# A change to a kernel

A Trainium2 kernel in raw Bass. Each change is traced through the code before it is run; then its result is given, and at the end why.

## The inputs

From the reference program:

~~~python
kernel_name = 'mk_conv_preact_d2_conv_nchw64_r2_425499'
~~~

The reference program's inputs, by name, type and shape:

~~~text
x: float32 [16, 32, 128, 128]
L0_conv_att_w1: float32 [17, 32]
L0_conv_bn_gamma: float32 [17]
L0_conv_bn_beta: float32 [17]
L0_conv_att_w2: float32 [4, 17]
L0_conv_weight: float32 [4, 32, 1, 3, 3]
L0_conv_conv1_w: float32 [32, 32]
L0_conv_conv1_b: float32 [32]
L1_conv_w_hidden: float32 [192, 32]
L1_conv_w_dw: float32 [192, 1, 3, 3]
L1_conv_norm_w: float32 [64]
L1_conv_norm_b: float32 [64]
L1_conv_w_out: float32 [32, 64]
~~~

## The kernel

This version passes the check below. Parts that the changes do not touch are left out, as marked.

~~~python
from contextlib import ExitStack
from itertools import islice
import numpy as np
import concourse.bass as bass
from concourse import mybir
EPS = 1e-5
TEMPERATURE = 30.0
X_SCALE = 256.0
TINY = 1e-30
TABLES = {"tables": (("identity", 128), ("inverse", 64), ("w_out", 64)),
          "weights": (("quarter_mean", 128), ("eye", 32), ("w1", 128), ("w2", 4), ("dyn_w", 36), ("conv1", 32),
                      ("conv1_b", 1), ("gamma", 1), ("beta", 1), ("hidden_qk", 32), ("dw_qk", 9), ("hidden_v", 32),
                      ("dw_v", 9), ("norm_w", 1), ("norm_b", 1))}
def constants():
    p = np.arange(128)
    same_channel = (p[:, None] % 32 == p[None, :] % 32).astype(np.float32)
    out = {"identity": np.eye(128, dtype=np.float32), "quarter_mean": same_channel / 4}
    out["eye"] = np.tile(np.eye(32, dtype=np.float32), (4, 1))
    u, v = np.meshgrid(np.arange(8), np.arange(8), indexing="ij")
    u, v = u.ravel(), v.ravel()
    spectra = np.zeros((9, 3, 64, 10, 10), np.float64)
    for dy in range(3):
# ... lines 23 to 29 left out
    row, tap = np.divmod(np.arange(72), 9)
# ... lines 31 to 33 left out
    out["inverse"] = (np.concatenate([np.cos(a) + np.sin(a), np.sin(a) - np.cos(a)]) / 64).astype(np.float32)
    return out
def build(nc, t, out):
    f32, f16 = mybir.dt.float32, mybir.dt.float16
    ALU, ACT, X_AXIS = mybir.AluOpType, mybir.ActivationFunctionType, mybir.AxisListType.X
    x = t["x"]
    NB, C, H, W = x.shape
    PIX = H * W
    Q = 4
    QPIX = PIX // Q
    NCH = QPIX // 512
    WP = W + 2
    HALF = H // 2 + 2
    BAND = H // Q + 2
    WIN = 100
    LAST = 2 * NB - 1
    def dram(name, shape, dt):
        return nc.dram_tensor(name, shape, dt, kind="Internal").ap()
# ... lines 52 to 54 left out
    with ctx:
        def sb(name, cols, dt=f32, rows=128):
            return ctx.enter_context(nc.sbuf_tensor(name, [rows, cols], dt))[:, :]
        banks = [ctx.enter_context(nc.psum_tensor(f"bank{i}", [128, 512], f32))[:, :] for i in range(8)]
        def semaphore(name):
            return ctx.enter_context(nc.semaphore(name))
        def positive(value):
            return not isinstance(value, int) or value > 0
        s_small_in = semaphore("small_in")
        s_x_in = [semaphore(f"x_in{s}") for s in range(3)]
        s_x2_out = [semaphore(f"x2_out{s}") for s in range(3)]
        s_pads_stored = semaphore("pads_stored")
        s_xn_out = semaphore("xn_out")
        s_transforms_in = semaphore("transforms_in")
        s_xs_in = [semaphore(f"xs_in{s}") for s in range(2)]
        s_res_in = semaphore("res_in")
        s_out_stored = semaphore("out_stored")
        s_x_edges = semaphore("x_edges")
        s_pads_zero = semaphore("pads_zero")
        s_pool_consts = semaphore("pool_consts")
        s_win_room = semaphore("win_room")
        s_prep = semaphore("prep")
        s_prep_qk = semaphore("prep_qk")
        s_prep_v = semaphore("prep_v")
        s_qk_t = semaphore("qk_t")
        s_v_t = semaphore("v_t")
        s_hidden_hi = semaphore("hidden_hi")
        s_v_hi = semaphore("v_hi")
        s_low_qk = semaphore("low_qk")
        s_low_parts = semaphore("low_parts")
        s_taps_mm = semaphore("taps_mm")
        s_taps = semaphore("taps")
        s_g_mm = semaphore("g_mm")
        s_g_ready = semaphore("g_ready")
        s_st = {k: semaphore(f"st{k}") for k in (1, 2)}
        s_mv = semaphore("mv")
        s_mean_mm = semaphore("mean_mm")
        s_dev = semaphore("dev")
        s_dev_sq = semaphore("dev_sq")
        s_varq = semaphore("varq")
        s_var_mm = semaphore("var_mm")
        s_ve = semaphore("ve")
        s_rstd = semaphore("rstd")
        s_neg_mean = semaphore("neg_mean")
        s_centred = semaphore("centred")
        s_halo_zero = semaphore("halo_zero")
        s_shift1 = semaphore("shift1")
        s_quarter_xn = semaphore("quarter_xn")
        s_pooled_mm = semaphore("pooled_mm")
        s_pooled = semaphore("pooled")
        s_hid_mm = semaphore("hid_mm")
        s_hid = semaphore("hid")
        s_hid_relu = semaphore("hid_relu")
        s_logit_mm = semaphore("logit_mm")
        s_neg_max = semaphore("neg_max")
        s_neg_max_t = semaphore("neg_max_t")
        s_gate_exp = semaphore("gate_exp")
        s_gate_den = semaphore("gate_den")
        s_gate = semaphore("gate")
        s_chan_scale = semaphore("chan_scale")
        s_exps = semaphore("exps")
        s_exp_inv = semaphore("exp_inv")
        s_att = semaphore("att")
        s_att_mm = semaphore("att_mm")
        s_att_all = semaphore("att_all")
        s_agg = semaphore("agg")
        s_taps_w = semaphore("taps_w")
        s_conv_w = semaphore("conv_w")
        s_conv_mm = semaphore("conv_mm")
        s_x2_ready = semaphore("x2_ready")
        s_scale2 = semaphore("scale2")
        s_shift2 = semaphore("shift2")
        s_xh_ready = semaphore("xh_ready")
        s_x2n_ready = semaphore("x2n_ready")
        s_xl_ready = semaphore("xl_ready")
        s_win_ready = semaphore("win_ready")
        s_hidden_mm = semaphore("hidden_mm")
        s_h_ready = semaphore("h_ready")
        s_q_mm = semaphore("q_mm")
        s_q_copied = semaphore("q_copied")
        s_k_mm = semaphore("k_mm")
        s_prod_ready = semaphore("prod_ready")
        s_inverse_mm = semaphore("inverse_mm")
        s_y_ready = semaphore("y_ready")
        s_part_sums = semaphore("part_sums")
        s_sums = semaphore("sums")
        s_neg_mu = semaphore("neg_mu")
        s_y_centred = semaphore("y_centred")
        s_squared = semaphore("squared")
        s_sq_sums = semaphore("sq_sums")
        s_var_eps = semaphore("var_eps")
        s_root = semaphore("root")
        s_y_norm = semaphore("y_norm")
        s_turned = semaphore("turned")
        s_t_copied = semaphore("t_copied")
        s_v_mm = semaphore("v_mm")
        s_gated = semaphore("gated")
        s_project_mm = semaphore("project_mm")
        s_res_done = semaphore("res_done")
        def at(ap, offset, *dims):
            return bass.AP(tensor=ap.tensor, offset=ap.offset + offset, ap=[ap.ap[0]] + [list(d) for d in dims])
        v_banks = [banks[5], banks[7], banks[3]]
        taps_banks = [banks[5], banks[6]]
        WORDS = 53200
        arena = sb("arena", WORDS)
        top = [0]
        def take(cols, dt=f32):
            words = cols if dt == f32 else (cols + 1) // 2
            a = arena[:, top[0]:top[0] + words]
            top[0] += words
            assert top[0] <= WORDS, top[0]
            return a if dt == f32 else a.bitcast(dt)
# ... lines 167 to 172 left out
        small = {}
# ... lines 174 to 179 left out
        tiny = {n: take(c) for n, c in (("v_scale", 1), ("v_shift", 1), ("part_sums", 64), ("neg_mu", 64),
                                        ("sq_sums", 16), ("var_eps", 16), ("rstd", 16))}
# ... lines 182 to 203 left out
        hwin = take(128 * 128)
        Y = take(64 * 64)
        q_sb = [take(512) for _ in range(4)]
        prod = [take(512) for _ in range(2)]
        squares = take(1024)
# ... lines 209 to 213 left out
        G_q = take(64 * 64)
        G_k = take(64 * 128)
        win = [take(1632, f16) for _ in range(2)]
        block = ctx.enter_context(nc.Block())
        def image(b):
            return b if 0 <= b < NB else None
        def psum_of(t, r):
            return banks[r] if t == 0 else banks[(4, 5, 6, 0)[r]]
        PIECES = ((0, 0), (0, 1), (0, 2), (0, 3), (1, 3), (1, 0), (1, 1), (1, 2))
# ... lines 223 to 315 left out
        def _(pool):
# ... lines 317 to 342 left out
            def roots(u):
                for p in range(8):
                    pool.wait_ge(s_var_eps, 8 * u + p + 1)
                    slot = slice(8 * (p % 2), 8 * (p % 2) + 8)
                    pool.tensor_tensor(tiny["rstd"][:, slot], tiny["var_eps"][:, slot], powers, ALU.pow).then_inc(s_root, 1)
                    pool.wait_ge(s_root, 8 * u + p + 1)
# ... lines 349 to 351 left out
        def _(pe):
# ... lines 353 to 390 left out
            TAPS = ((0, 1), (0, 0), (0, 2), (1, 0), (1, 2), (2, 0), (2, 2), (1, 1), (2, 1))
# ... lines 392 to 432 left out
            t_bank, f_bank, i_bank = banks[4], banks[6], banks[7]
            def hidden_group(u, g, ring):
                if g % 4 == 0:
                    pe.wait_ge(s_win_ready, 8 * u + g // 4 + 1)
                if g < 2 and positive(16 * u):
                    pe.wait_ge(s_q_copied, 16 * u)
                if ring == 4 and g == 1:
                    pe.wait_ge(s_x2_ready, NCH * NB)
                if positive(32 * u + g + 1 - ring):
                    pe.wait_ge(s_h_ready, 32 * u + g + 1 - ring)
                w = win[g // 4 % 2]
                for i in range(4):
                    first = (4 * (g % 4) + i) * WIN
                    for low, high in ((0, 64), (64, WIN)):
                        mm = pe.matmul(banks[g % ring][low:high, 128 * i:128 * i + 128], w[:, first + low:first + high], hidden_w,
                                       start=True, stop=True)
                mm.then_inc(s_hidden_mm, 1)
            def v_chunk(u, half, k, jr, groups, between):
                chunk = 2 * k + jr
                if chunk == 1:
                    pe.wait_ge(s_y_ready, 8 * (u + 1))
                if chunk > 2:
                    pe.wait_ge(s_gated, 8 * u + chunk - 2)
                for tap in range(9):
                    dy, dx = tap // 3, tap % 3
                    for s in range(2):
                        row = 8 * (2 * s + jr) + dy
                        mm = pe.matmul(v_banks[chunk % 3][64 * s:64 * s + 64, :], v_w[:, 64 * tap:64 * tap + 64],
                                       at(xs[half], row * WP + 32 * k + dx, [32 * WP, 2], [WP, 8], [1, 32]),
                                       start=tap == 0, stop=tap == 8)
                    if (tap + 1) * groups // 9 > tap * groups // 9:
                        between()
                mm.then_inc(s_v_mm, 1)
            def turn(u, k, jr):
                pe.wait_ge(s_y_norm, 8 * u + 2 * k + jr + 1)
                if k + jr > 0:
                    pe.wait_ge(s_t_copied, 8 * u + 2 * k + jr)
                for i in range(4):
                    tr = pe.transpose(t_bank[:, 128 * i:128 * i + 128],
                                      at(Y, 8 * k + 4 * jr + i, [32, 128]), ident)
                tr.then_inc(s_turned, 1)
            def project(u, k):
                if k > 0:
                    pe.wait_ge(s_res_done, 4 * u + k)
                for jr in range(2):
                    pe.wait_ge(s_gated, 8 * u + 2 * k + jr + 1)
                    mm = pe.matmul(f_bank[64 * jr:64 * jr + 64, :], small["w_out"], gated[jr], start=True, stop=True)
                mm.then_inc(s_project_mm, 1)
            def front(u, half, tail):
                groups = iter(range(32 if u is not None else 0))
                def hidden(n=1):
                    for g in islice(groups, n):
                        hidden_group(u, g, 4 if tail is None else 3)
                if tail is None:
                    hidden(8)
                    beside(NB, 5)
                    hidden(8)
                    beside(NB, 7)
                    hidden(16)
                    return
                v_half = 1 - half
                v_chunk(tail, v_half, 0, 0, 6, hidden)
                v_chunk(tail, v_half, 0, 1, 6, hidden)
                turn(tail, 0, 0)
                v_chunk(tail, v_half, 1, 0, 4, hidden)
                turn(tail, 0, 1)
                hidden(1)
                for k in range(1, 4):
                    v_chunk(tail, v_half, k, 1, 3, hidden)
                    project(tail, k - 1)
                    turn(tail, k, 0)
                    if k < 3:
                        v_chunk(tail, v_half, k + 1, 0, 3, hidden)
                    if k < 3 or u is None:
                        turn(tail, k, 1)
            def spectral(u, tail):
                def inverse(n):
                    pe.wait_ge(s_prod_ready, 16 * u + n + 1)
                    if n % 2 == 0:
                        if positive(8 * u + n // 2):
                            pe.wait_ge(s_y_ready, 8 * u + n // 2)
                    if n == 0 and tail is not None:
                        pe.wait_ge(s_gated, 8 * u)
                    for lam in range(2):
                        mm = pe.matmul(i_bank[64 * lam:64 * lam + 64, 256 * (n % 2):256 * (n % 2) + 256], small["inverse"],
                                       at(prod[n % 2], 64 * lam, [128, 4], [1, 64]), start=True, stop=True)
                    mm.then_inc(s_inverse_mm, 1)
                pe.wait_ge(s_h_ready, 32 * (u + 1))
                for n in range(16):
                    if positive(16 * u + n - 1):
                        pe.wait_ge(s_q_copied, 16 * u + n - 1)
                    for i in range(4):
                        ch = 4 * n + i
                        half = i % 2
                        mm = pe.matmul(banks[n % 2][64 * half:64 * half + 64, 128 * (i // 2):128 * (i // 2) + 128],
                                       G_q[0:WIN, 64 * ch:64 * ch + 64], hwin[0:WIN, 128 * ch:128 * ch + 128], start=True, stop=True)
                    mm.then_inc(s_q_mm, 1)
                    if n == 0 and tail is not None:
                        turn(tail, 3, 1)
                    if positive(16 * u + n - 1):
                        pe.wait_ge(s_prod_ready, 16 * u + n - 1)
                    for i in range(4):
                        ch = 4 * n + i
                        mm = pe.matmul(banks[2 + n % 2][:, 128 * i:128 * i + 128], G_k[0:WIN, 128 * ch:128 * ch + 128],
                                       hwin[0:WIN, 128 * (64 + ch):128 * (64 + ch) + 128], start=True, stop=True)
                    mm.then_inc(s_k_mm, 1)
                    if n == 1 and tail is not None:
                        project(tail, 3)
                    if n > 0:
                        inverse(n - 1)
                inverse(15)
            front(0, 0, None)
            spectral(0, None)
            with pe.Fori(0, NB - 1) as b:
                for half in (1, 0):
                    u = 2 * b + 2 - half
                    front(u, half, u - 1)
                    spectral(u, u - 1)
            front(LAST, 1, LAST - 1)
            spectral(LAST, LAST - 1)
# ... lines 553 to 555 left out
        def _(act):
# ... lines 557 to 563 left out
            def evacuate(b, k):
                if k == 0 and b > 2:
                    act.wait_ge(s_xl_ready, 4 * (b - 2))
                t, r = PIECES[k]
                act.wait_ge(s_conv_mm, NCH * b + (r + 1 if t == 0 else 8))
                act.activation(x2[b % 3][:, columns(k)], psum_of(t, r), ACT.Identity, bias=tiny[f"x2_bias{b % 2}"]).then_inc(s_x2_ready, 1)
# ... lines 570 to 580 left out
            def high(b, i):
                if b is not None:
                    rows = slice(16 * i, 16 * i + 16)
                    act.wait_ge(s_x2n_ready, 2 * b + 1 + i)
                    if b == 0:
                        act.wait_ge(s_pads_stored, 32)
                    if b > 0:
                        act.wait_ge(s_xn_out, 128 * b)
                    act.activation(xh.rearrange("p (h w) -> p h w", w=WP)[:, rows, 1:W + 1],
                                   x2[b % 3].rearrange("p (h w) -> p h w", w=W)[:, rows, :], ACT.Copy).then_inc(s_xh_ready, 1)
# ... lines 591 to 634 left out
            Y_sq = Y.rearrange("p (s c j) -> p s c j", s=2, j=32)
            def windows_out(u, g, ring):
                pr, k = g // 4, g % 4
                first = 64 * (pr // 4) + 32 * (pr // 2 % 2) + 8 * k + 4 * (pr % 2)
                act.wait_ge(s_hidden_mm, 32 * u + g + 1)
                act.activation(h_rows[0:WIN, :, first:first + 4],
                               banks[g % ring][0:WIN, :].rearrange("p (i c) -> p c i", i=4), ACT.Copy).then_inc(s_h_ready, 1)
            def square(u, p):
                act.wait_ge(s_y_centred, 8 * u + p + 1)
                if p > 1:
                    act.wait_ge(s_sq_sums, 8 * u + p - 1)
                act.activation(squares[:, 512 * (p % 2):512 * (p % 2) + 512].rearrange("p (s c j) -> p s c j", s=2, j=4),
                               Y_sq[:, :, :, 4 * p:4 * p + 4], ACT.Square).then_inc(s_squared, 1)
            def turned_out(u, k, jr):
                act.wait_ge(s_turned, 8 * u + 2 * k + jr + 1)
                if k > 0:
                    act.wait_ge(s_project_mm, 4 * u + k)
                for lam in range(2):
                    ins = act.activation(at(gated[jr], 256 * lam, [32, 8], [8, 4], [1, 8]),
                                         at(banks[4], 64 * lam, [8, 8], [128, 4], [1, 8]), ACT.Identity,
                                         bias=tiny["v_shift"], scale=tiny["v_scale"])
                ins.then_inc(s_t_copied, 1)
            def front(u, tail):
                groups = iter(range(32 if u is not None else 0))
                def some(n):
                    for g in islice(groups, n):
                        windows_out(u, g, 4 if tail is None else 3)
                if tail is None:
                    some(8)
                    high(NB - 2, 0)
                    high(NB - 2, 1)
                    some(8)
                    norm(NB - 1, 0)
                    norm(NB - 1, 1)
                    some(16)
                    high(NB - 1, 0)
                    high(NB - 1, 1)
                    act.wait_ge(s_xl_ready, 4 * NB)
                    return
                some(4)
                square(tail, 0)
                some(1)
                square(tail, 1)
                some(4)
                square(tail, 2)
                for p, groups_before in enumerate((3, 4, 4, 3, 3, 3, 3)):
                    some(groups_before)
                    turned_out(tail, p // 2, p % 2)
                    if p + 3 < 8:
                        square(tail, p + 3)
                if u is None:
                    turned_out(tail, 3, 1)
            def spectral(u, tail):
                if tail is not None:
                    turned_out(tail, 3, 1)
                for n in range(16):
                    if n % 2 == 1 and n >= 3:
                        inverse_out(u, n // 2 - 1)
                    act.wait_ge(s_q_mm, 16 * u + n + 1)
                    if positive(16 * u + n - 3):
                        act.wait_ge(s_prod_ready, 16 * u + n - 3)
                    for half in range(2):
                        src = banks[n % 2][64 * half:64 * half + 64, 0:256].rearrange("p (i j) -> p i j", i=2)
                        for to in range(2):
                            ins = act.activation(at(q_sb[n % 4][64 * to:64 * to + 64, :], 128 * half, [256, 2], [1, 128]), src, ACT.Copy)
                    ins.then_inc(s_q_copied, 1)
                inverse_out(u, 7)
            def inverse_out(u, e):
                act.wait_ge(s_inverse_mm, 16 * u + 2 * e + 2)
                act.activation(Y_out[:, 8 * e:8 * e + 8, :, :], banks[7].rearrange("p (c s j) -> p c s j", s=2, j=32),
                               ACT.Copy).then_inc(s_y_ready, 1)
# ... lines 706 to 717 left out
        def _(dve):
            T = tiny
# ... lines 720 to 758 left out
            dve.tensor_scalar(T["v_scale"], small["norm_w"], T["v_back"], None, ALU.mult)
            dve.tensor_scalar(T["v_shift"], small["norm_b"], T["v_back"], None, ALU.mult)
# ... lines 761 to 770 left out
            def first_stats(b, pieces):
                if b is not None:
                    dve.wait_ge(s_x_in[b % 3], 64 * (b // 3 + 1))
                    for k in pieces:
                        dve.bn_stats(st1[:, 6 * k:6 * k + 6], xq[b % 3][:, W + 512 * k:W + 512 * k + 512]).then_inc(s_st[1], 1)
# ... lines 776 to 780 left out
            def low(b, i):
                if b is not None:
                    dve.wait_ge(s_xh_ready, 2 * b + 1 + i // 2)
                    rows = slice(8 * i, 8 * i + 8)
                    padded = lambda a: a.rearrange("p (h w) -> p h w", w=WP)[:, rows, 1:W + 1]
                    dve.tensor_tensor(padded(xl), x2[b % 3].rearrange("p (h w) -> p h w", w=W)[:, rows, :], padded(xh),
                                      ALU.subtract).then_inc(s_xl_ready, 1)
# ... lines 788 to 901 left out
            sq4 = [squares[:, 512 * i:512 * i + 512].rearrange("p (s c j) -> p s c j", s=2, j=4) for i in range(2)]
            by_chan = lambda a: a.rearrange("p s c j -> p s j c")
            over = lambda a: a.rearrange("p (s j) -> p s j", s=2).unsqueeze(2).broadcast_to([128, 2, 64, 4])
            pair = lambda a: a.rearrange("p (s j) -> p s j", s=2)
            def window(u, half, r, b=None):
                if positive(32 * u + 4 * (r - 1)):
                    dve.wait_ge(s_hidden_mm, 32 * u + 4 * (r - 1))
                if r == 0:
                    dve.wait_ge(s_xs_in[half], 64 * (b + 1))
                dve.tensor_copy(win[r % 2][:, 0:16 * WIN].rearrange("p (j y x) -> p j y x", y=10, x=10),
                                     at(xs[half], 8 * r * WP, [8, 16], [WP, 10], [1, 10])).then_inc(s_win_ready, 1)
            def channel_sums(u, i):
                dve.wait_ge(s_y_ready, 8 * u + 2 * i + 2)
                part = T["neg_mu"] if i == 0 else T["part_sums"]
                dve.tensor_reduce(pair(part), by_chan(Y4[:, :, 16 * i:16 * i + 16, :]), X_AXIS, ALU.add).then_inc(s_part_sums, 1)
                dve.wait_ge(s_part_sums, 4 * u + i + 1)
                if i > 0:
                    dve.tensor_tensor(T["neg_mu"], T["neg_mu"], T["part_sums"], ALU.add).then_inc(s_sums, 1)
                    dve.wait_ge(s_sums, 3 * u + i)
            def negative_mean(u):
                channel_sums(u, 3)
                dve.tensor_scalar(T["neg_mu"], T["neg_mu"], -1.0 / 64, None, ALU.mult).then_inc(s_neg_mu, 1)
                dve.wait_ge(s_neg_mu, u + 1)
            def centre(u, p):
                piece = Y4[:, :, :, 4 * p:4 * p + 4]
                neg_mu = pair(T["neg_mu"])[:, :, 4 * p:4 * p + 4].unsqueeze(2).broadcast_to([128, 2, 64, 4])
                dve.tensor_tensor(piece, piece, neg_mu, ALU.add).then_inc(s_y_centred, 1)
            def variance(u, p):
                dve.wait_ge(s_squared, 8 * u + p + 1)
                slot = slice(8 * (p % 2), 8 * (p % 2) + 8)
                dve.tensor_reduce(pair(T["sq_sums"][:, slot]), by_chan(sq4[p % 2]), X_AXIS, ALU.add).then_inc(s_sq_sums, 1)
                dve.wait_ge(s_sq_sums, 8 * u + p + 1)
                dve.tensor_scalar(T["var_eps"][:, slot], T["sq_sums"][:, slot], 1.0 / 64, EPS, ALU.mult, ALU.add).then_inc(s_var_eps, 1)
            def scale(u, p):
                piece = Y4[:, :, :, 4 * p:4 * p + 4]
                dve.wait_ge(s_root, 8 * u + p + 1)
                dve.wait_ge(s_y_centred, 8 * u + p + 1)
                slot = slice(8 * (p % 2), 8 * (p % 2) + 8)
                dve.tensor_tensor(piece, piece, over(T["rstd"][:, slot]), ALU.mult).then_inc(s_y_norm, 1)
            def gate(u, k, jr):
                dve.wait_ge(s_t_copied, 8 * u + 2 * k + jr + 1)
                dve.wait_ge(s_v_mm, 8 * u + 2 * k + jr + 1)
                dve.tensor_tensor(gated[jr], gated[jr], v_banks[(2 * k + jr) % 3], ALU.mult).then_inc(s_gated, 1)
            def residual(u, k):
                dve.wait_ge(s_project_mm, 4 * u + k + 1)
                if k == 0:
                    dve.wait_ge(s_res_in, 64 * (u + 1))
                piece = at(res, 32 * k, [1024, 2], [W, 8], [1, 32])
                dve.tensor_tensor(piece, banks[6].rearrange("p (l r w) -> p l r w", l=2, r=8), piece, ALU.add).then_inc(s_res_done, 1)
            def front(u, half, tail):
                rows = iter(range(2, 8) if u is not None else ())
                def windows(n=1):
                    for r in islice(rows, n):
                        window(u, half, r)
                if tail is None:
                    second_stats(NB - 1, range(4, NCH))
                    aggregate(NB + 2, NB - 1, None)
                    windows(2)
                    quarter_variance(NB + 2, None)
                    low(NB - 2, 0)
                    low(NB - 2, 1)
                    variance_eps(NB + 2)
                    shifts(NB + 2, NB - 1, None)
                    low(NB - 2, 2)
                    low(NB - 2, 3)
                    windows(4)
                    for i in range(4):
                        low(NB - 1, i)
                    return
                negative_mean(tail)
                centre(tail, 0)
                centre(tail, 1)
                windows()
                variance(tail, 0)
                centre(tail, 2)
                windows()
                variance(tail, 1)
                scale(tail, 0)
                for p in range(8):
                    if p + 3 < 8:
                        centre(tail, p + 3)
                    if p + 2 < 8:
                        variance(tail, p + 2)
                    if p + 1 < 8:
                        scale(tail, p + 1)
                    if p in (0, 1, 2, 4):
                        windows()
                    if p < 7 or u is None:
                        gate(tail, p // 2, p % 2)
                    if p in (2, 4, 6):
                        residual(tail, p // 2 - 1)
            def spectral(u, tail, nxt):
                if tail is not None:
                    gate(tail, 3, 1)
                for n in range(16):
                    dve.wait_ge(s_q_copied, 16 * u + n + 1)
                    dve.wait_ge(s_k_mm, 16 * u + n + 1)
                    if positive(16 * u + n - 1):
                        dve.wait_ge(s_inverse_mm, 16 * u + n - 1)
                    dve.tensor_tensor(prod[n % 2], banks[2 + n % 2], q_sb[n % 4], ALU.mult).then_inc(s_prod_ready, 1)
                    if n == 1 and tail is not None:
                        residual(tail, 3)
                    if nxt is not None and n in (8, 11):
                        window(nxt[0], nxt[1], (n - 8) // 3, nxt[2])
                    if n in (5, 9, 13):
                        channel_sums(u, (n - 5) // 4)
# ... lines 1008 to 1011 left out
            spectral(0, None, (1, 1, 0))
# ... lines 1013 to 1021 left out
def kernel(**inputs):
# ... lines 1023 to 1025 left out
    def padded(v, rows):
        return np.pad(v, ((0, rows - v.shape[0]), (0, 0)))
    def column(v):
        return v.reshape(-1, 1)
    hidden, dw = a["L1_conv_w_hidden"], a["L1_conv_w_dw"].reshape(192, 9)
    w_out = a["L1_conv_w_out"].T
    zero = np.zeros_like(w_out)
    dyn = a["L0_conv_weight"].reshape(4, 32, 3, 3)
    arrays = {
# ... lines 1035 to 1037 left out
        "dyn_w": np.tile(dyn.transpose(1, 0, 2, 3).reshape(32, 36), (4, 1)),
        "conv1": np.tile(a["L0_conv_conv1_w"].T, (4, 1)),
        "conv1_b": np.tile(column(a["L0_conv_conv1_b"]), (4, 1)),
# ... lines 1041 to 1043 left out
        "hidden_v": np.tile(hidden[128:], (2, 1)), "dw_v": np.tile(dw[128:], (2, 1)),
        "norm_w": np.tile(column(a["L1_conv_norm_w"]), (2, 1)), "norm_b": np.tile(column(a["L1_conv_norm_b"]), (2, 1)),
# ... lines 1046 to 1052 left out
    t = {n: nc.dram_tensor(f"{n}_in", v.shape, mybir.dt.from_np(v.dtype), kind="ExternalInput").ap() for n, v in arrays.items()}
    out = nc.dram_tensor("out", a["x"].shape, mybir.dt.float32, kind="ExternalOutput").ap()
# ... lines 1055 to 1058 left out
~~~

## The check

Each version is built for the chip and then run in the instruction-level simulator with its race detector on. The run must end, and the outputs must be finite and agree with the reference within bounds. A version can fail by a data race, a semaphore race, a deadlock, NaN or inf, wrong values, a read of memory that it has not written, or a refusal by the build. The simulator fills memory that was never written with NaN and refuses most reads of bytes that still belong to an earlier tile.

## Change 1, to the kernel above

~~~diff
--- before.py
+++ after.py
@@ -7,7 +7,7 @@
 TEMPERATURE = 30.0
 X_SCALE = 256.0
 TINY = 1e-30
-TABLES = {"tables": (("identity", 128), ("inverse", 64), ("w_out", 64)),
+TABLES = {"tables": (("identity", 128), ("inverse", 128), ("w_out", 64)),
           "weights": (("quarter_mean", 128), ("eye", 32), ("w1", 128), ("w2", 4), ("dyn_w", 36), ("conv1", 32),
                       ("conv1_b", 1), ("gamma", 1), ("beta", 1), ("hidden_qk", 32), ("dw_qk", 9), ("hidden_v", 32),
                       ("dw_v", 9), ("norm_w", 1), ("norm_b", 1))}
@@ -31,7 +31,8 @@
     out["tap_rows"] = np.pad((tap == np.arange(9)[:, None]).astype(np.float32), ((0, 0), (0, 56)))
     out["row_mask"] = np.pad(np.repeat(row[:, None] == np.arange(8), 64, axis=1), ((0, 24), (0, 0))).astype(np.float32)
     a = 2 * np.pi * ((u[:, None] * u[None, :] + v[:, None] * v[None, :]) % 8) / 8
-    out["inverse"] = (np.concatenate([np.cos(a) + np.sin(a), np.sin(a) - np.cos(a)]) / 64).astype(np.float32)
+    both = np.concatenate([np.cos(a) + np.sin(a), np.sin(a) - np.cos(a)], axis=1) / 64
+    out["inverse"] = np.tile(both, (2, 1)).astype(np.float32)
     return out
 def build(nc, t, out):
     f32, f16 = mybir.dt.float32, mybir.dt.float16
@@ -136,12 +137,9 @@
         s_prod_ready = semaphore("prod_ready")
         s_inverse_mm = semaphore("inverse_mm")
         s_y_ready = semaphore("y_ready")
-        s_part_sums = semaphore("part_sums")
-        s_sums = semaphore("sums")
-        s_neg_mu = semaphore("neg_mu")
+        s_pixel_stats = semaphore("pixel_stats")
+        s_pixel_mean = semaphore("pixel_mean")
         s_y_centred = semaphore("y_centred")
-        s_squared = semaphore("squared")
-        s_sq_sums = semaphore("sq_sums")
         s_var_eps = semaphore("var_eps")
         s_root = semaphore("root")
         s_y_norm = semaphore("y_norm")
@@ -153,7 +151,9 @@
         s_res_done = semaphore("res_done")
         def at(ap, offset, *dims):
             return bass.AP(tensor=ap.tensor, offset=ap.offset + offset, ap=[ap.ap[0]] + [list(d) for d in dims])
-        v_banks = [banks[5], banks[7], banks[3]]
+        v_banks = [banks[3], banks[5], banks[7]]
+        k_banks = [banks[2], banks[3], banks[4]]
+        i_banks = [banks[5], banks[7]]
         taps_banks = [banks[5], banks[6]]
         WORDS = 53200
         arena = sb("arena", WORDS)
@@ -177,8 +177,7 @@
         v_w = take(9 * 64, f16)
         dw_t = take(128)
         powers = take(8)
-        tiny = {n: take(c) for n, c in (("v_scale", 1), ("v_shift", 1), ("part_sums", 64), ("neg_mu", 64),
-                                        ("sq_sums", 16), ("var_eps", 16), ("rstd", 16))}
+        tiny = {n: take(c) for n, c in (("v_scale", 1), ("v_shift", 1), ("pixel_stats", 96), ("pixel_mean", 32), ("var_eps", 32), ("rstd", 32))}
         phases = top[0]
         xq = [take(BAND * W) for _ in range(3)]
         x2_1, x2_2, x2_0 = [take(QPIX) for _ in range(3)]
@@ -203,9 +202,8 @@
         top[0] = phases
         hwin = take(128 * 128)
         Y = take(64 * 64)
-        q_sb = [take(512) for _ in range(4)]
-        prod = [take(512) for _ in range(2)]
-        squares = take(1024)
+        q_sb = [take(512) for _ in range(2)]
+        prod = [take(1024) for _ in range(4)]
         gated = [take(512) for _ in range(2)]
         res = take(2048)
         xs_1, xs_0 = [take(HALF * WP, f16) for _ in range(2)]
@@ -343,7 +341,7 @@
             def roots(u):
                 for p in range(8):
                     pool.wait_ge(s_var_eps, 8 * u + p + 1)
-                    slot = slice(8 * (p % 2), 8 * (p % 2) + 8)
+                    slot = slice(8 * (p % 4), 8 * (p % 4) + 8)
                     pool.tensor_tensor(tiny["rstd"][:, slot], tiny["var_eps"][:, slot], powers, ALU.pow).then_inc(s_root, 1)
                     pool.wait_ge(s_root, 8 * u + p + 1)
             with pool.Fori(0, 2 * NB) as u:
@@ -430,12 +428,12 @@
                 if b < 0:
                     pe.wait_ge(s_g_ready, 24)
             pe.wait_ge(s_x2_ready, NCH * (NB - 1) + 5)
-            t_bank, f_bank, i_bank = banks[4], banks[6], banks[7]
+            t_bank, f_bank = banks[4], banks[6]
             def hidden_group(u, g, ring):
                 if g % 4 == 0:
                     pe.wait_ge(s_win_ready, 8 * u + g // 4 + 1)
-                if g < 2 and positive(16 * u):
-                    pe.wait_ge(s_q_copied, 16 * u)
+                if g < 2 and positive(8 * u):
+                    pe.wait_ge(s_q_copied, 8 * u)
                 if ring == 4 and g == 1:
                     pe.wait_ge(s_x2_ready, NCH * NB)
                 if positive(32 * u + g + 1 - ring):
@@ -447,13 +445,17 @@
                         mm = pe.matmul(banks[g % ring][low:high, 128 * i:128 * i + 128], w[:, first + low:first + high], hidden_w,
                                        start=True, stop=True)
                 mm.then_inc(s_hidden_mm, 1)
-            def v_chunk(u, half, k, jr, groups, between):
+            def v_chunk(u, half, k, jr, groups, between, before_last=None):
                 chunk = 2 * k + jr
-                if chunk == 1:
-                    pe.wait_ge(s_y_ready, 8 * (u + 1))
+                if chunk == 0:
+                    pe.wait_ge(s_prod_ready, 16 * u + 14)
+                if chunk in (1, 2):
+                    pe.wait_ge(s_y_ready, 8 * (u + 1) - 2 + chunk)
                 if chunk > 2:
                     pe.wait_ge(s_gated, 8 * u + chunk - 2)
                 for tap in range(9):
+                    if tap == 8 and before_last is not None:
+                        before_last()
                     dy, dx = tap // 3, tap % 3
                     for s in range(2):
                         row = 8 * (2 * s + jr) + dy
@@ -491,65 +493,86 @@
                     hidden(16)
                     return
                 v_half = 1 - half
-                v_chunk(tail, v_half, 0, 0, 6, hidden)
-                v_chunk(tail, v_half, 0, 1, 6, hidden)
-                turn(tail, 0, 0)
-                v_chunk(tail, v_half, 1, 0, 4, hidden)
-                turn(tail, 0, 1)
-                hidden(1)
-                for k in range(1, 4):
-                    v_chunk(tail, v_half, k, 1, 3, hidden)
-                    project(tail, k - 1)
+                hidden(2)
+                for k in range(4):
+                    v_chunk(tail, v_half, k, 1, (4, 5, 4, 3)[k], hidden)
+                    if k > 0:
+                        project(tail, k - 1)
                     turn(tail, k, 0)
                     if k < 3:
-                        v_chunk(tail, v_half, k + 1, 0, 3, hidden)
+                        v_chunk(tail, v_half, k + 1, 0, (5, 5, 4)[k], hidden)
                     if k < 3 or u is None:
                         turn(tail, k, 1)
-            def spectral(u, tail):
-                def inverse(n):
-                    pe.wait_ge(s_prod_ready, 16 * u + n + 1)
-                    if n % 2 == 0:
-                        if positive(8 * u + n // 2):
-                            pe.wait_ge(s_y_ready, 8 * u + n // 2)
-                    if n == 0 and tail is not None:
+            def spectral(u, half, tail):
+                def q_octet(m):
+                    if positive(8 * u + m - 1):
+                        pe.wait_ge(s_q_copied, 8 * u + m - 1)
+                    for pair in range(4):
+                        for par in range(2):
+                            ch = 8 * m + 2 * pair + par
+                            mm = pe.matmul(banks[m % 2][64 * par:64 * par + 64, 128 * pair:128 * pair + 128],
+                                           G_q[0:WIN, 64 * ch:64 * ch + 64], hwin[0:WIN, 128 * ch:128 * ch + 128], start=True, stop=True)
+                    mm.then_inc(s_q_mm, 1)
+                def k_quad(n, octet=None):
+                    if positive(16 * u + n - 2):
+                        pe.wait_ge(s_prod_ready, 16 * u + n - 2)
+                    if n == 1 and tail is not None:
+                        pe.wait_ge(s_gated, 8 * u - 1)
+                    if n == 2 and tail is not None:
+                        pe.wait_ge(s_t_copied, 8 * u)
+                    for pair in range(2):
+                        for part in range(2):
+                            if octet is not None and pair == 1 and part == 1:
+                                inverse_inputs(octet)
+                            for par in range(2):
+                                ch = 4 * n + 2 * pair + par
+                                mm = pe.matmul(k_banks[n % 3][64 * par:64 * par + 64, 256 * part + 128 * pair:256 * part + 128 * pair + 128],
+                                               G_k[0:WIN, 128 * ch + 64 * part:128 * ch + 64 * part + 64],
+                                               hwin[0:WIN, 128 * (64 + ch):128 * (64 + ch) + 128], start=True, stop=True)
+                    mm.then_inc(s_k_mm, 1)
+                def inverse_inputs(m):
+                    pe.wait_ge(s_prod_ready, 16 * u + 2 * m + 2)
+                    if positive(8 * u + m - 1):
+                        pe.wait_ge(s_y_ready, 8 * u + m - 1)
+                    if m == 1 and tail is not None:
                         pe.wait_ge(s_gated, 8 * u)
-                    for lam in range(2):
-                        mm = pe.matmul(i_bank[64 * lam:64 * lam + 64, 256 * (n % 2):256 * (n % 2) + 256], small["inverse"],
-                                       at(prod[n % 2], 64 * lam, [128, 4], [1, 64]), start=True, stop=True)
+                def inverse_octet(m):
+                    for part in range(2):
+                        for par in range(2):
+                            for lam in range(2):
+                                mm = pe.matmul(i_banks[par][64 * lam:64 * lam + 64, 256 * (m % 2):256 * (m % 2) + 256],
+                                               small["inverse"][64 * par:64 * par + 64, 64 * part:64 * part + 64],
+                                               at(prod[m % 4][64 * par:64 * par + 64, :], 256 * part + 64 * lam, [512, 2], [128, 2], [1, 64]),
+                                               start=part == 0, stop=part == 1)
                     mm.then_inc(s_inverse_mm, 1)
                 pe.wait_ge(s_h_ready, 32 * (u + 1))
-                for n in range(16):
-                    if positive(16 * u + n - 1):
-                        pe.wait_ge(s_q_copied, 16 * u + n - 1)
-                    for i in range(4):
-                        ch = 4 * n + i
-                        half = i % 2
-                        mm = pe.matmul(banks[n % 2][64 * half:64 * half + 64, 128 * (i // 2):128 * (i // 2) + 128],
-                                       G_q[0:WIN, 64 * ch:64 * ch + 64], hwin[0:WIN, 128 * ch:128 * ch + 128], start=True, stop=True)
-                    mm.then_inc(s_q_mm, 1)
-                    if n == 0 and tail is not None:
-                        turn(tail, 3, 1)
-                    if positive(16 * u + n - 1):
-                        pe.wait_ge(s_prod_ready, 16 * u + n - 1)
-                    for i in range(4):
-                        ch = 4 * n + i
-                        mm = pe.matmul(banks[2 + n % 2][:, 128 * i:128 * i + 128], G_k[0:WIN, 128 * ch:128 * ch + 128],
-                                       hwin[0:WIN, 128 * (64 + ch):128 * (64 + ch) + 128], start=True, stop=True)
-                    mm.then_inc(s_k_mm, 1)
-                    if n == 1 and tail is not None:
+                q_octet(0)
+                if tail is not None:
+                    turn(tail, 3, 1)
+                for m in range(8):
+                    if m < 7:
+                        q_octet(m + 1)
+                    if m in (2, 4, 6):
+                        k_quad(2 * m, m - 1)
+                        inverse_octet(m - 2)
+                        inverse_octet(m - 1)
+                    else:
+                        k_quad(2 * m)
+                    k_quad(2 * m + 1)
+                    if m == 0 and tail is not None:
                         project(tail, 3)
-                    if n > 0:
-                        inverse(n - 1)
-                inverse(15)
+                v_chunk(u, half, 0, 0, 0, None, lambda: inverse_inputs(7))
+                inverse_octet(6)
+                inverse_octet(7)
             front(0, 0, None)
-            spectral(0, None)
+            spectral(0, 0, None)
             with pe.Fori(0, NB - 1) as b:
                 for half in (1, 0):
                     u = 2 * b + 2 - half
                     front(u, half, u - 1)
-                    spectral(u, u - 1)
+                    spectral(u, half, u - 1)
             front(LAST, 1, LAST - 1)
-            spectral(LAST, LAST - 1)
+            spectral(LAST, 1, LAST - 1)
             front(None, 0, LAST)
             project(LAST, 3)
         @block.scalar
@@ -632,19 +655,12 @@
                         evacuate(here, k)
             h_rows = hwin.rearrange("p (c j) -> p c j", j=128)
             Y_out = Y.rearrange("p (s c j) -> p c s j", s=2, j=32)
-            Y_sq = Y.rearrange("p (s c j) -> p s c j", s=2, j=32)
             def windows_out(u, g, ring):
                 pr, k = g // 4, g % 4
                 first = 64 * (pr // 4) + 32 * (pr // 2 % 2) + 8 * k + 4 * (pr % 2)
                 act.wait_ge(s_hidden_mm, 32 * u + g + 1)
                 act.activation(h_rows[0:WIN, :, first:first + 4],
                                banks[g % ring][0:WIN, :].rearrange("p (i c) -> p c i", i=4), ACT.Copy).then_inc(s_h_ready, 1)
-            def square(u, p):
-                act.wait_ge(s_y_centred, 8 * u + p + 1)
-                if p > 1:
-                    act.wait_ge(s_sq_sums, 8 * u + p - 1)
-                act.activation(squares[:, 512 * (p % 2):512 * (p % 2) + 512].rearrange("p (s c j) -> p s c j", s=2, j=4),
-                               Y_sq[:, :, :, 4 * p:4 * p + 4], ACT.Square).then_inc(s_squared, 1)
             def turned_out(u, k, jr):
                 act.wait_ge(s_turned, 8 * u + 2 * k + jr + 1)
                 if k > 0:
@@ -671,38 +687,27 @@
                     high(NB - 1, 1)
                     act.wait_ge(s_xl_ready, 4 * NB)
                     return
-                some(4)
-                square(tail, 0)
-                some(1)
-                square(tail, 1)
-                some(4)
-                square(tail, 2)
-                for p, groups_before in enumerate((3, 4, 4, 3, 3, 3, 3)):
+                for p, groups_before in enumerate((6, 5, 5, 5, 4, 4, 3)):
                     some(groups_before)
                     turned_out(tail, p // 2, p % 2)
-                    if p + 3 < 8:
-                        square(tail, p + 3)
                 if u is None:
                     turned_out(tail, 3, 1)
             def spectral(u, tail):
                 if tail is not None:
                     turned_out(tail, 3, 1)
-                for n in range(16):
-                    if n % 2 == 1 and n >= 3:
-                        inverse_out(u, n // 2 - 1)
-                    act.wait_ge(s_q_mm, 16 * u + n + 1)
-                    if positive(16 * u + n - 3):
-                        act.wait_ge(s_prod_ready, 16 * u + n - 3)
-                    for half in range(2):
-                        src = banks[n % 2][64 * half:64 * half + 64, 0:256].rearrange("p (i j) -> p i j", i=2)
-                        for to in range(2):
-                            ins = act.activation(at(q_sb[n % 4][64 * to:64 * to + 64, :], 128 * half, [256, 2], [1, 128]), src, ACT.Copy)
-                    ins.then_inc(s_q_copied, 1)
-                inverse_out(u, 7)
+                for m in range(8):
+                    act.wait_ge(s_q_mm, 8 * u + m + 1)
+                    if positive(16 * u + 2 * m - 2):
+                        act.wait_ge(s_prod_ready, 16 * u + 2 * m - 2)
+                    act.activation(q_sb[m % 2], banks[m % 2], ACT.Copy).then_inc(s_q_copied, 1)
+                    if m % 2 == 1 and m >= 3:
+                        inverse_out(u, m // 2 - 1)
+                inverse_out(u, 3)
             def inverse_out(u, e):
-                act.wait_ge(s_inverse_mm, 16 * u + 2 * e + 2)
-                act.activation(Y_out[:, 8 * e:8 * e + 8, :, :], banks[7].rearrange("p (c s j) -> p c s j", s=2, j=32),
-                               ACT.Copy).then_inc(s_y_ready, 1)
+                act.wait_ge(s_inverse_mm, 8 * u + 2 * e + 2)
+                for par in range(2):
+                    act.activation(Y_out[:, 16 * e + par:16 * e + 16:2, :, :],
+                                   i_banks[par].rearrange("p (c s j) -> p c s j", s=2, j=32), ACT.Copy).then_inc(s_y_ready, 1)
             front(0, None)
             spectral(0, None)
             act.wait_ge(s_xn_out, 128 * NB)
@@ -899,10 +904,7 @@
                 weights(after)
                 first_stats(later, range(3, NCH))
             Y4 = Y.rearrange("p (s c j) -> p s c j", s=2, j=32)
-            sq4 = [squares[:, 512 * i:512 * i + 512].rearrange("p (s c j) -> p s c j", s=2, j=4) for i in range(2)]
-            by_chan = lambda a: a.rearrange("p s c j -> p s j c")
             over = lambda a: a.rearrange("p (s j) -> p s j", s=2).unsqueeze(2).broadcast_to([128, 2, 64, 4])
-            pair = lambda a: a.rearrange("p (s j) -> p s j", s=2)
             def window(u, half, r, b=None):
                 if positive(32 * u + 4 * (r - 1)):
                     dve.wait_ge(s_hidden_mm, 32 * u + 4 * (r - 1))
@@ -910,33 +912,29 @@
                     dve.wait_ge(s_xs_in[half], 64 * (b + 1))
                 dve.tensor_copy(win[r % 2][:, 0:16 * WIN].rearrange("p (j y x) -> p j y x", y=10, x=10),
                                      at(xs[half], 8 * r * WP, [8, 16], [WP, 10], [1, 10])).then_inc(s_win_ready, 1)
-            def channel_sums(u, i):
-                dve.wait_ge(s_y_ready, 8 * u + 2 * i + 2)
-                part = T["neg_mu"] if i == 0 else T["part_sums"]
-                dve.tensor_reduce(pair(part), by_chan(Y4[:, :, 16 * i:16 * i + 16, :]), X_AXIS, ALU.add).then_inc(s_part_sums, 1)
-                dve.wait_ge(s_part_sums, 4 * u + i + 1)
-                if i > 0:
-                    dve.tensor_tensor(T["neg_mu"], T["neg_mu"], T["part_sums"], ALU.add).then_inc(s_sums, 1)
-                    dve.wait_ge(s_sums, 3 * u + i)
-            def negative_mean(u):
-                channel_sums(u, 3)
-                dve.tensor_scalar(T["neg_mu"], T["neg_mu"], -1.0 / 64, None, ALU.mult).then_inc(s_neg_mu, 1)
-                dve.wait_ge(s_neg_mu, u + 1)
+            def pixel_stats(u, p):
+                if p == 0:
+                    dve.wait_ge(s_y_ready, 8 * (u + 1))
+                for s in range(2):
+                    for j in range(0, 4, 2):
+                        first = 24 * (p % 4) + 12 * s + 3 * j
+                        ins = dve.bn_stats(T["pixel_stats"][:, first:first + 6], at(Y, 2048 * s + 4 * p + j, [32, 64], [1, 2]))
+                ins.then_inc(s_pixel_stats, 1)
+            def variance(u, p):
+                dve.wait_ge(s_pixel_stats, 8 * u + p + 1)
+                slot = slice(8 * (p % 4), 8 * (p % 4) + 8)
+                dve.tensor_scalar(T["var_eps"][:, slot], at(T["pixel_stats"], 24 * (p % 4) + 2, [3, 8]), 1.0 / 64, EPS, ALU.mult,
+                                  ALU.add).then_inc(s_var_eps, 1)
+                dve.tensor_copy(T["pixel_mean"][:, slot], at(T["pixel_stats"], 24 * (p % 4) + 1, [3, 8])).then_inc(s_pixel_mean, 1)
             def centre(u, p):
                 piece = Y4[:, :, :, 4 * p:4 * p + 4]
-                neg_mu = pair(T["neg_mu"])[:, :, 4 * p:4 * p + 4].unsqueeze(2).broadcast_to([128, 2, 64, 4])
-                dve.tensor_tensor(piece, piece, neg_mu, ALU.add).then_inc(s_y_centred, 1)
-            def variance(u, p):
-                dve.wait_ge(s_squared, 8 * u + p + 1)
-                slot = slice(8 * (p % 2), 8 * (p % 2) + 8)
-                dve.tensor_reduce(pair(T["sq_sums"][:, slot]), by_chan(sq4[p % 2]), X_AXIS, ALU.add).then_inc(s_sq_sums, 1)
-                dve.wait_ge(s_sq_sums, 8 * u + p + 1)
-                dve.tensor_scalar(T["var_eps"][:, slot], T["sq_sums"][:, slot], 1.0 / 64, EPS, ALU.mult, ALU.add).then_inc(s_var_eps, 1)
+                dve.wait_ge(s_pixel_mean, 8 * u + p + 1)
+                dve.tensor_tensor(piece, piece, over(T["pixel_mean"][:, 8 * (p % 4):8 * (p % 4) + 8]), ALU.subtract).then_inc(s_y_centred, 1)
             def scale(u, p):
                 piece = Y4[:, :, :, 4 * p:4 * p + 4]
                 dve.wait_ge(s_root, 8 * u + p + 1)
                 dve.wait_ge(s_y_centred, 8 * u + p + 1)
-                slot = slice(8 * (p % 2), 8 * (p % 2) + 8)
+                slot = slice(8 * (p % 4), 8 * (p % 4) + 8)
                 dve.tensor_tensor(piece, piece, over(T["rstd"][:, slot]), ALU.mult).then_inc(s_y_norm, 1)
             def gate(u, k, jr):
                 dve.wait_ge(s_t_copied, 8 * u + 2 * k + jr + 1)
@@ -968,43 +966,46 @@
                     for i in range(4):
                         low(NB - 1, i)
                     return
-                negative_mean(tail)
-                centre(tail, 0)
+                for p in range(3):
+                    pixel_stats(tail, p)
+                    variance(tail, p)
+                    if p == 1:
+                        centre(tail, 0)
+                scale(tail, 0)
+                windows()
                 centre(tail, 1)
+                scale(tail, 1)
                 windows()
-                variance(tail, 0)
-                centre(tail, 2)
-                windows()
-                variance(tail, 1)
-                scale(tail, 0)
                 for p in range(8):
-                    if p + 3 < 8:
-                        centre(tail, p + 3)
-                    if p + 2 < 8:
-                        variance(tail, p + 2)
-                    if p + 1 < 8:
-                        scale(tail, p + 1)
-                    if p in (0, 1, 2, 4):
-                        windows()
+                    if p < 5:
+                        pixel_stats(tail, p + 3)
+                        variance(tail, p + 3)
                     if p < 7 or u is None:
                         gate(tail, p // 2, p % 2)
+                    if p < 6:
+                        centre(tail, p + 2)
+                        scale(tail, p + 2)
                     if p in (2, 4, 6):
                         residual(tail, p // 2 - 1)
+                    if p > 0:
+                        windows()
             def spectral(u, tail, nxt):
                 if tail is not None:
                     gate(tail, 3, 1)
                 for n in range(16):
-                    dve.wait_ge(s_q_copied, 16 * u + n + 1)
+                    m, second = n // 2, n % 2
+                    dve.wait_ge(s_q_copied, 8 * u + m + 1)
                     dve.wait_ge(s_k_mm, 16 * u + n + 1)
-                    if positive(16 * u + n - 1):
-                        dve.wait_ge(s_inverse_mm, 16 * u + n - 1)
-                    dve.tensor_tensor(prod[n % 2], banks[2 + n % 2], q_sb[n % 4], ALU.mult).then_inc(s_prod_ready, 1)
+                    if positive(8 * u + m - 3):
+                        dve.wait_ge(s_inverse_mm, 8 * u + m - 3)
+                    parts = lambda a: a.rearrange("p (part x) -> p part x", part=2)
+                    dve.tensor_tensor(parts(prod[m % 4][:, 512 * second:512 * second + 512]), parts(k_banks[n % 3]),
+                                      q_sb[m % 2][:, 256 * second:256 * second + 256].unsqueeze(1).broadcast_to([128, 2, 256]),
+                                      ALU.mult).then_inc(s_prod_ready, 1)
                     if n == 1 and tail is not None:
                         residual(tail, 3)
                     if nxt is not None and n in (8, 11):
                         window(nxt[0], nxt[1], (n - 8) // 3, nxt[2])
-                    if n in (5, 9, 13):
-                        channel_sums(u, (n - 5) // 4)
             dve.wait_ge(s_win_room, 2)
             window(0, 0, 0, 0)
             window(0, 0, 1, 0)
~~~

### Trace

1. Hunks in diff order.
 - `TABLES`/`constants`: `inverse` becomes 128 columns, tiled on both partition halves.
 - Semaphores: `part_sums`, `sums`, `neg_mu`, `squared`, `sq_sums` go; `pixel_stats`, `pixel_mean` come.
 - Banks: `v_banks` 3,5,7; `k_banks` 2,3,4; `i_banks` 5,7.
 - Arena: new `tiny`, `q_sb` 2x512, `prod` 4x1024, `squares` gone.
 - Pool `roots`: slots `p % 4`.
 - PE: `hidden_group`, `v_chunk`, `front`, and `spectral` in octets and quads.
 - ACT: `square` gone, one copy per octet, `inverse_out` in two halves.
 - DVE: `bn_stats` per pixel; new `variance`, `centre`, `front`, `spectral`.

2. Space. Before `phases`, growth is 64 + 16 = 80 words; after it, -1024 + 3072 - 1024 = +1024. Visible takes with H=W=128 (8 chunks of 512 per quarter): 16384+4096+1024+4096+1024+2048+8580+4096+8192+1632 = 51172 words. The visible tables, weights and `tiny` give about 1385 more, so 52557 of 53200. Some takes and the phase-one buffers are left out, so neither the total nor the exact overlay with phase one can be formed. `res` and `xs` shift up 1024 words; their load waits are not printed.

3. Algebra. `q_octet` puts channel 8m+2·pair+par at partitions 64·par, column 128·pair. `k_quad` puts 4n+2·pair+par at 64·par, column 256·part+128·pair. The product takes `q_sb` columns 256·second, broadcast over part; with n = 2m+second the channels agree. The inverse reads `256 * part + 64 * lam, [512, 2], [128, 2], [1, 64]`, so channel order is second, pair. Bank column index 4(m%2)+2·second+pair is c, and `16 * e + par:16 * e + 16:2` gives 16e+par+2c. The weights slice `64 * part` of `both` is the old row half. The sum over part replaces the 128-row contraction. Values match.

4. PSUM accumulation. Does a second `start` destroy an open group? Within an octet, (par, lam) names a distinct bank and partition half; each has one start at part 0 and one stop at part 1. Octet m+1 starts after octet m's stop, and clears bits, not data, as the Trainium skill's PSUM page states. Row tiles 0 and 64 write different banks, so the row-tile collision is avoided too.

5. Banks 0 to 4.
 - `q_octet(m)` waits `s_q_copied` 8u+m-1, the copy of octet m-2.
 - `k_quad(n)` waits `s_prod_ready` 16u+n-2, the product of quad n-3.
 - n=1 enters bank 3, last held by chunk 6: `s_gated` 8u-1 is exactly seven gates.
 - n=2 enters bank 4: `s_t_copied` 8u covers `turn(tail,3,1)`.
 - n=0 enters bank 2, last held by hidden groups: `s_h_ready` 32(u+1).
 - `hidden_group` g=2 returns to bank 2 without a product wait. Was quad 15 read? `inverse_inputs(7)` earlier on PE waited 16u+16. Closed.

6. Banks 5 and 7. Octets 0,1 wait `s_y_ready` 8u and `s_gated` 8u, so chunks 5 and 7 are consumed. Octets 2,3 wait 8u+2; 4,5 wait 8u+4; 6,7 wait 8u+6; `inverse_out` adds two per call. Chunk 0 in bank 3 waits product 16u+14, quad 13, the last user. Chunk 1 waits 8u+7, the bank 5 copy; chunk 2 waits 8u+8, the bank 7 copy. Chunk 3 waits `s_gated` 8u+1. All exact.
 At u=0, could phase-one reads of these banks linger? PE's `s_win_ready` for later windows follows the DVE's `variance_eps` and `shifts` calls, `s_h_ready` 32 follows ACT's norms, and `s_x2_ready` follows the evacuations. The bodies of `beside` are left out.

7. SBUF rings. `q_sb[m%2]` is rewritten after product 16u+2m-2, both quads of octet m-2. `prod[m%4]` is rewritten after `s_inverse_mm` 8u+m-3, octet m-4. At m=0 that is 8u-3, octet 4 of the previous u. Good.

8. Does spectral deadlock? PE m=2: `q_octet(3)`, then `k_quad(4, 1)` waits 16u+4, products of quads 0 to 3, already fed. Octets 0,1 follow. ACT at m=3 copies octet 3, issued by PE at m=2, then needs inverse 8u+2. PE m=4 needs y 8u+2 and product 8; ACT and DVE can give both. DVE n=12 (m=6) needs inverse 8u+3, issued at PE m=4. PE m=6 needs y 8u+4 from ACT m=5. At the end y 8u+6 comes from ACT m=7, whose octet 7 was issued at PE m=6. No cycle.

9. Does front deadlock? PE hidden totals: 2, 6, 11, 16, 21, 25, 29, 32 around the seven turns; ACT's counts 6,5,5,5,4,4,3 land on the same totals.
 - DVE first waits y 8(u+1), then scales piece 0, then window 2 needs `s_hidden_mm` 32u+4, met within chunk 1.
 - Window 3 needs 8, met in chunk 2 after `turn(0,0)`, which needs only scale 0.
 - p=1: gate 1 needs hidden to 11 (window 2, present) and scale 1. Window 4 needs 12, in chunk 3.
 - p=2: gate 2 needs hidden to 16 (window 3) and scale 2; window 5 needs 16.
 - p=3: gate 3 needs group 20, window 5, present. p=4: group 24 needs window 6, made at p=3. p=5: group 28 needs window 7, made at p=4.
 - Six windows: two before the loop, four at p=1..4. With `u` None, `gate` p=7 meets `turn(tail,3,1)`.
 No cycle.

10. Pixel statistics. The input walks `[32, 64], [1, 2]`, so even elements are pixel j and odd are j+1. Six outputs per call start at 24(p%4)+12s+3j, j=0,2; means are at +1 and scaled variances at +2, step 3, eight of them. With count 64, `1.0 / 64` yields the variance; the old sum of squares over 64 agrees. The Trainium skill does not describe this instruction's field layout or whether a two-dimensional free pattern is accepted; the step of interleaved halves is the one uncertainty.
 Slot reuse: `pixel_stats(p+3)` overwrites slot p-1, whose `s_pixel_mean` and `s_root` were already waited by `centre` and `scale` of p-1. `rstd` slot p-1 was read by a scale ahead of the new `s_var_eps` increment, in a strict FIFO. Reads are ordered by waits: `s_pixel_stats`, `s_pixel_mean`, `s_root`, `s_y_centred`. The mean copy after the scalar op reads other words of the same ready slot.

11. Removed waits. `s_sq_sums` and `s_squared` guarded `squares`, `sq_sums` and the Square's read of `Y`, all gone. The halves: `spectral(u, half)` and front's `1 - half` name the same xs for one u (0→0, 1→1, LAST→1). `s_v_mm` stays eight per u, so the early chunk 0 does not alter counts. Product operands have one PSUM input, legal for DVE.

12. Weighing. No fault follows from printed lines. Riskiest access: the quads in banks 3 and 4 while the old tail drains, closed by `pe.wait_ge(s_gated, 8 * u - 1)` and `pe.wait_ge(s_t_copied, 8 * u)`. Residual risk is the unprinted overlay and the `bn_stats` pattern. The forecast is a pass.

Verdict before the run: it passes the check (chance of passing: 80 in 100).

### Result

The version failed with a data race.

~~~text
RaceCondition: Single-core race (core 0)
WRITE(arena) without proper synchronization with prior op READ(arena) that updates xn_out to 1936, but this WRITE only waited on xn_out >= 1920. The prior op is SDMA packets on HWDGE queue of SP (qSPDynamicHW) engines 0,1,2,3,4,5,6,7,8,9,10,11,12,13,14,15 (#259 on engine 0).
Prior Instruction I-360 :  SP DMACopy wait:S[xl_ready]>=64 out=[dt.float16@xn_d_set+16224130:[[16900, 32], [4160, 4], [1, 1040]]] in=[dt.float16@arena_set+52692:[[106400, 32], [1040, 4], [1, 1040]]] queue=qSPDynamicHW mode=Copy oob_is_err=True cce_op=AluOpType.bypass single_packet=False ant_dge_precooked=True  update:S[xn_out]+=16
Current Instruction I-12332 : DVE TensorTensor wait:S[k_mm]>=8 out=[dt.float32@arena_set+26090:[[53200, 128], [1, 512]]] in=[dt.float32@bank3_set:[[512, 128], [1, 512]], dt.float32@arena_set+22250:[[53200, 128], [0, 2], [1, 256]]] op=AluOpType.mult  update:S[prod_ready]++1
~~~

## Trying a fix

I-12332, waiting `k_mm>=8`, is the first unit's product n = 7. Its 512 words start at 26090: the second half of `prod[3]`. Prior I-360 reads arena from fp16 offset 52692, word 26346, for 2080 words while storing the last image. The write ends at 26602, overlapping 256 words. DVE knows only `xn_out` 1920 (15 times 128); that store updates it to 1936. The change's `prod = [take(1024) for _ in range(4)]` ends 2128 words past the old `prod`, while phase one moved only 80. A repair by a wait on `s_xn_out` must supply completion of all last-image stores, 128 * NB, before this write. ACT's printed wait protects `gated` but comes after `spectral(0, None)`. Products 0 to 6 end at 26090, so one DVE wait at n = 7 suffices and keeps the new ring.

~~~diff
--- before.py
+++ after.py
@@ -999,4 +999,6 @@
                     if positive(8 * u + m - 3):
                         dve.wait_ge(s_inverse_mm, 8 * u + m - 3)
+                    if tail is None and n == 7:
+                        dve.wait_ge(s_xn_out, 128 * NB)
                     parts = lambda a: a.rearrange("p (part x) -> p part x", part=2)
                     dve.tensor_tensor(parts(prod[m % 4][:, 512 * second:512 * second + 512]), parts(k_banks[n % 3]),
~~~

The full count of 2048 orders every last-image store before the overlapping product, and later products follow in DVE order. The stores need `xl_ready` 64, which DVE supplies in the preceding front, so a deadlock is unlikely. No space or semaphore count changes. The remaining risk is a fault hidden so far: the shifted `res` and `xs` loads, whose waits are left out, or the strided `bn_stats`. A pass is likely. Chance of passing: 84 in 100.

The patched version passed the check.

The run confirms that the DVE wait at n = 7 closes the race and that no second fault stood behind it in the simulator; the patched version was not run on a chip. The patch cures the fault. It gives up only the overlap of the first unit's products from n = 7 with the remaining stores, and keeps the ring of four. Moving ACT's `act.wait_ge(s_xn_out, 128 * NB)` before its `spectral(0, None)` would likely serve too, untested.

## Why change 1 failed

The deciding rule, in the Trainium skill's DMA page, is that only the full completion count shows a DMA to be done; here the stores share `s_xn_out`, so the total is the safe count. Before the change `prod` needed no such wait: counted from `phases`, it ended at +23552, below +25344, where the `x2` buffers end and the source of I-360 begins (26346 - 1002). The enlarged ring ends at +25600. A chip could store product values in place of the image: possible harm, not run.

The trace in hindsight. Step 2 went wrong where it wrote that "the phase-one buffers are left out". Some are, so the total and the full overlay cannot be formed, but the arena diff prints `xq` and the `x2` buffers, and so both sequences from `phases` far enough to show, without knowing `phases`, that `prod` newly runs past the `x2` buffers into words whose phase-one takes are left out. The step noted the +1024 shift of `res` and `xs` but did not ask what the growth of `prod` itself covers. Step 12 then kept the overlay only as a residual risk and ranked the PSUM banks above it.

Step 7 checked `prod` only against its own ring; at u=0 the first writes of `prod[0..3]` meet no inverse wait, and the previous users of those words were never listed. No printed DVE line before the products waits for all the stores. Step 6 asked about phase-one leftovers only for PSUM.

Step 2's 1385 words before `phases` is also too many: the message's addresses imply `phases` = 1002. The `bn_stats` doubt in step 10 is settled for the simulator, since the patched version keeps that call and passes.

To carry over. When a buffer grows in an arena whose layouts share one start, compare its new end with each earlier-phase buffer's offset, and check that its first write to the shared words is ordered after every earlier use of them. Where that use is a DMA and a wait on its semaphore gives the order, the wait needs the DMA's full completion count.
